# Two attention layers, a graph attention layer and a gated recurrence

A Trainium2 kernel in raw Bass, and a series of changes to it. Each change is traced through the code, then its result is given.

The kernel keeps `x` in SBUF as 64 tiles of 128 rows, handled as 16 chunks of four tiles, and runs an attention phase, a graph attention phase and a recurrence phase over it. In each phase every engine runs its own instruction stream, and semaphores with cumulative counts order the streams. Matrix products issued through `product` take operands split into `hi` and `lo` parts and accumulate three terms per operand pair in PSUM. In the recurrence, `body` runs once per half and works on two chunk buffers, `s.me` and `s.other`. The PSUM tensors `high` and `ring` hold gate sums, transposes and the final transposed state, which `leave` adds into `x`.

## The inputs

The reference program's inputs, by name, type and shape:

~~~text
x: float32 [128, 64, 256]
adj: float32 [64, 64]
L0_gnn_Wq: float32 [256, 256]
L0_gnn_bq: float32 [256]
L0_gnn_Wk: float32 [256, 256]
L0_gnn_bk: float32 [256]
L0_gnn_Wv: float32 [256, 256]
L0_gnn_bv: float32 [256]
L0_gnn_Wo: float32 [256, 256]
L0_gnn_bo: float32 [256]
L1_gnn_w_qkv: float32 [256, 768]
L1_gnn_w_proj: float32 [256, 256]
L1_gnn_b_proj: float32 [256]
L1_gnn_ln_gamma: float32 [256]
L1_gnn_ln_beta: float32 [256]
L2_gnn_W: float32 [256, 256]
L2_gnn_a: float32 [512, 1]
L2_gnn_beta: float32 [1]
L3_gnn_w3_w: float32 [256, 512]
L3_gnn_w3_b: float32 [256]
L3_gnn_u3_w: float32 [256, 256]
L3_gnn_u3_b: float32 [256]
L3_gnn_w4_w: float32 [256, 512]
L3_gnn_w4_b: float32 [256]
L3_gnn_w5_w: float32 [256, 512]
L3_gnn_w5_b: float32 [256]
L3_gnn_u5_w: float32 [256, 256]
L3_gnn_u5_b: float32 [256]
~~~

## The kernel

This version passes the check below. Parts that the changes do not touch are left out, as marked.

~~~python
import concourse.bass as bass
from concourse import mybir
from contextlib import ExitStack
import numpy as np
F32 = mybir.dt.float32
F32R = mybir.dt.float32r
ALU = mybir.AluOpType
ACT = mybir.ActivationFunctionType
AX = mybir.AxisListType
B, N, D = 128, 64, 256
HEADS = 8
HD = D // HEADS
P = 128
EPS = 1e-5
ALPHA = 0.2
TILES = B * N // P
CT = 4
CW = CT * P
CHUNKS = TILES // CT
FT = D // P
BANK = 512
STEPS = 3
MASKED = -3e38
# ... lines 24 to 30 left out
def exists(chunk):
    return not isinstance(chunk, int) or 0 <= chunk < CHUNKS
class Phase(ExitStack):
# ... lines 34 to 37 left out
    def semaphore(self, nc, name):
        self.handles.append(nc.alloc_semaphore(name))
# ... lines 40 to 43 left out
def f32(ap):
    return ap.bitcast(F32)
class Parts:
    def __init__(self, ctx, nc, name, shape):
        self.hi = ctx.enter_context(nc.sbuf_tensor(name + "_hi", shape, F32R))
        self.lo = ctx.enter_context(nc.sbuf_tensor(name + "_lo", shape, F32R))
def product(pe, out, stationary, moving, begins=True, ends=True):
    terms = []
    for s, m in zip(stationary, moving):
        terms += [(s[0], m[0]), (s[0], m[1]), (s[1], m[0])]
    for n, (s, m) in enumerate(terms):
        last = pe.matmul(out, s, m, start=(begins and n == 0),
                         stop=(ends and n == len(terms) - 1))
    return last
# ... lines 58 to 63 left out
def attention_phase(nc, x, ident, psum, layers, first_load):
    scores, ring = psum
    R = P // HD
    T = 2 * CHUNKS
    SCALE = float(np.float32(1.0) / np.sqrt(np.float32(HD)))
    with Phase(nc) as ctx:
        def sb(name, shape, dt=F32):
            return ctx.enter_context(nc.sbuf_tensor(f"at_{name}", shape, dt))
        def sem(name):
            return ctx.semaphore(nc, f"at_{name}")
        names = ["q", "k", "v", "o"]
        parts = [{n: Parts(ctx, nc, f"at{l}_w{n}", [P, FT, D]) for n in names} for l in range(2)]
        stage = sb("stage", [P, len(names), FT, D])
        adj2 = sb("adj2", [P, N])
        masks = [sb("mask0", [P, N]), sb("mask1", [P, N])]
        mask_step = sb("mask_step", [P, N])
        out_bias = [sb("out_bias0", [P, D]), sb("out_bias1", [P, D])]
        col_bias = sb("col_bias", [P, 3, FT])
        bv_rows = sb("bv_rows", [P, FT, P])
        gamma = sb("gamma", [P, D])
        beta = sb("beta", [P, D])
        beta_less_one = sb("beta_less_one", [P, CT, D])
        stats = sb("stats", [P, 2 * CT, 6])
        mean_var = sb("mean_var", [P, 2 * CT, 2])
        var_eps = sb("var_eps", [P, 2 * CT])
        minus_mean = sb("minus_mean", [P, 2 * CT])
        rstd = sb("rstd", [P, 2, 2 * CT])
        shift_by = sb("shift_by", [P, 2, 2 * CT])
        minus_half = sb("minus_half", [P, 2 * CT])
        eps = sb("eps", [P, 2 * CT])
        carrier = sb("carrier", [P, 1])
        hn = sb("hn", [P, CT, D])
        hT = Parts(ctx, nc, "at_hT", [P, FT, CW])
        qT = sb("qT", [P, FT, CW])
# ... lines 98 to 138 left out
        pT_ready = sem("pT_ready")
        pT_copied = sem("pT_copied")
        oT_ready = sem("oT_ready")
        oT_hi_ready = sem("oT_hi_ready")
        oT_lo_ready = sem("oT_lo_ready")
        out_ready = sem("out_ready")
        x_biased = sem("x_biased")
        x_done = sem("x_done")
        o_bn = sem("o_bn")
        o_stats_ready = sem("o_stats_ready")
        o_n_ready = sem("o_n_ready")
        o_scaled = sem("o_scaled")
        x_plus_beta = sem("x_plus_beta")
        x_plus_o = sem("x_plus_o")
        x_final = sem("x_final")
        X_CUTS = [0, 1, 3, CHUNKS]
        w0, w1 = layers
        small = [(adj2[0:N, :], w0["adj"]), (adj2[N:P, :], w0["adj"])]
        small += [(col_bias[:, n, :], load_columns(w0[b])) for n, b in enumerate(("bq", "bk", "bv"))]
        small += [(out_bias[0][:], spread_rows(w0["bo"], P)), (out_bias[1][:], spread_rows(w1["bo"], P))]
        small += [(gamma[:], spread_rows(w1["gamma"], P)), (beta[:], spread_rows(w1["beta"], P))]
        def exists(c):
            return not isinstance(c, int) or 0 <= c < T
        def layer_of(c, lay):
            return c // CHUNKS if isinstance(c, int) else lay
        def in_first(c, lay):
            return exists(c) and layer_of(c, lay) == 0
        def in_second(c, lay):
            return exists(c) and layer_of(c, lay) == 1
        def x_of(c, lay, t, width):
            return x[:, bass.ds((c - layer_of(c, lay) * CHUNKS) * CT + t, width), :]
        def iterations(eng, body, last):
# ... lines 171 to 182 left out
        with nc.Block() as block:
# ... lines 184 to 200 left out
            def _(pool):
# ... lines 202 to 204 left out
                def norms(i, par, lay):
# ... lines 206 to 214 left out
                    if exists(i):
                        wait(pool, hn_ready, i + 1)
                    pool.tensor_tensor(var_eps[:, cols], mean_var[:, cols, 1], eps[:, cols], ALU.add)\
                        .then_inc(rstd_steps, 1)
# ... lines 219 to 226 left out
                def shift(i, par, r):
                    pool.wait_ge(s_max, i * R + r + 1)
                    sr = s[:, par, r, :, :, :].rearrange("p t m k -> p (t m) k")
                    pool.tensor_tensor(sr, sr, mx[:, r, :].unsqueeze(2).to_broadcast([P, CT * 2, N]),
                                       ALU.subtract).then_inc(s_shifted, 1)
                def normalise(i, par, r):
                    pool.wait_ge(p_rtotal, i * R + r + 1)
                    sr = s[:, par, r, :, :, :].rearrange("p t m k -> p (t m) k")
                    pool.tensor_tensor(sr, sr, rtotal[:, r, :].unsqueeze(2).to_broadcast([P, CT * 2, N]),
                                       ALU.mult).then_inc(p_ready, 1)
                def body(i, par, lay):
                    norms(i, par, lay)
                    if exists(i):
                        shift(i, par, 0)
                        shift(i, par, 1)
                    if in_first(i - 1, lay):
                        if isinstance(i, int) and i == 1:
                            pool.wait_ge(bias_ready, 1)
                        pool.wait_ge(hn_ready, i)
                        xc = x_of(i - 1, lay, 0, CT)
                        pool.tensor_tensor(xc, xc, out_bias[0][:].unsqueeze(1).to_broadcast([P, CT, D]),
                                           ALU.add).then_inc(x_biased, 1)
                    if in_second(i - 1, lay):
                        pool.wait_ge(hn_ready, i)
                        if in_second(i - 2, lay):
                            pool.wait_ge(x_plus_beta, 16 * (i - 1 - CHUNKS))
                        pool.dma_start(x_of(i - 1, lay, 0, CT), beta_less_one[:], accum_op=ALU.add)\
                            .then_inc(x_plus_beta, 16)
                    if in_second(i - 3, lay):
                        c = i - 3
                        d = c - CHUNKS
                        op = 1 - par
                        pool.wait_ge(x_done, c * 2 + 2)
                        if not exists(i - 1):
                            pool.wait_ge(x_plus_beta, 16 * CHUNKS)
                        if in_second(i - 4, lay):
                            pool.wait_ge(x_plus_o, 16 * d)
                        pool.dma_start(x_of(c, lay, 0, CT), o[:, op, :, :], accum_op=ALU.add).then_inc(x_plus_o, 16)
                    if exists(i):
                        shift(i, par, 2)
                        shift(i, par, 3)
                    if in_second(i - 3, lay):
                        pool.wait_ge(o_n_ready, d + 1)
                        pool.tensor_tensor(o_n[:, op, :, :], o_n[:, op, :, :],
                                           gamma[:].unsqueeze(1).to_broadcast([P, CT, D]),
                                           ALU.mult).then_inc(o_scaled, 1)
                    if exists(i):
                        for r in range(R):
                            normalise(i, par, r)
                norms(-2, 0, 0)
                iterations(pool, body, 3)
            @block.scalar
            def _(act):
                def normalise(i, par, lay):
                    act.wait_ge(rstd_ready, i + 3)
                    if exists(i + 1):
                        wait(act, xT_ready, (i + 2) * FT)
                    for t in range(CT):
                        last = act.activation(hn[:, t:t + 1, :], x_of(i + 2, lay, t, 1), ACT.Relu,
                                              bias=shift_by[:, par, t:t + 1], scale=rstd[:, par, t:t + 1])
                    last.then_inc(hn_ready, 1)
                def split_high(c):
                    for f in range(FT):
# ... lines 290 to 366 left out
            def _(dve):
# ... lines 368 to 399 left out
                def mask_and_max(i, par, r, lay):
                    dve.wait_ge(s_ready, i + 1)
                    dve.scalar_tensor_tensor(
                        sr(par, r), scores[:, r, :].rearrange("p (a k) -> p a k", k=N), SCALE,
                        masks[layer_of(i, lay)][:].unsqueeze(1).to_broadcast([P, CT * 2, N]),
                        ALU.mult, ALU.add).then_inc(s_masked, 1)
                    dve.wait_ge(s_masked, i * R + r + 1)
                    dve.reduce_max(mx[:, r, :], sr(par, r), AX.X).then_inc(s_max, 1)
# ... lines 408 to 412 left out
                def take_out(c, g, op, lay):
                    dve.wait_ge(out_ready, c * 2 + g + 1)
                    ob = ring[:, 2 + g, :].rearrange("p (t c) -> p t c", t=2)
                    if layer_of(c, lay) == 0:
                        xc = x_of(c, lay, 2 * g, 2)
                        dve.tensor_tensor(xc, xc, ob, ALU.add).then_inc(x_done, 1)
                    else:
                        dve.tensor_tensor(o[:, op, 2 * g:2 * g + 2, :], ob,
                                          out_bias[1][:].unsqueeze(1).to_broadcast([P, 2, D]),
                                          ALU.add).then_inc(x_done, 1)
                def body(i, par, lay):
                    if exists(i + 2):
# ... lines 425 to 428 left out
                    if exists(i + 1):
                        for f in range(FT):
                            dve.wait_ge(hT_hi_ready, (i + 1) * FT + f + 1)
                            dve.tensor_tensor(hT.lo[:, f, :], ring[:, f, :], f32(hT.hi[:, f, :]),
                                              ALU.subtract).then_inc(hT_lo_ready, 1)
                    if exists(i):
                        mask_and_max(i, par, 2, lay)
                    if exists(i - 2):
                        c = i - 2
                        if layer_of(c, lay) == 0:
                            dve.wait_ge(x_biased, c + 1)
                        elif in_second(i - 4, lay):
                            dve.wait_ge(x_plus_o, 16 * (i - 4 - CHUNKS + 1))
                            dve.wait_ge(o_n_ready, i - 4 - CHUNKS + 1)
                        take_out(c, 0, par, lay)
                    if exists(i):
                        mask_and_max(i, par, 3, lay)
                    if exists(i - 2):
                        take_out(i - 2, 1, par, lay)
                    if exists(i - 1):
                        c = i - 1
                        for g in range(2):
                            dve.wait_ge(oT_hi_ready, c * 2 + g + 1)
                            dve.tensor_tensor(
                                oT.lo[:].rearrange("p m (t g q) -> p g t m q", t=CT, g=2)[:, g],
                                ring[:, g, :].rearrange("p (t m q) -> p t m q", t=CT, m=FT),
                                f32(oT.hi[:]).rearrange("p m (t g q) -> p g t m q", t=CT, g=2)[:, g],
                                ALU.subtract).then_inc(oT_lo_ready, 1)
                    if exists(i):
                        for r in range(R):
                            sums(i, par, r)
                    if in_second(i - 2, lay):
                        c = i - 2
                        dve.wait_ge(x_done, c * 2 + 2)
                        o_norm_stats(c, c - CHUNKS, par)
                    if in_second(i - 4, lay):
                        c = i - 4
                        dve.wait_ge(o_scaled, c - CHUNKS + 1)
                        dve.wait_ge(x_plus_o, 16 * (c - CHUNKS + 1))
                        xc = x_of(c, lay, 0, CT)
                        dve.tensor_tensor(xc, xc, o_n[:, par, :, :], ALU.add).then_inc(x_final, 1)
                    if isinstance(i, int) and i == 0:
                        dve.wait_ge(bias_product, 1)
                        dve.tensor_tensor(out_bias[0][:], out_bias[0][:], scores[:, 0, 0:D], ALU.add)\
                            .then_inc(bias_ready, 1)
                    if isinstance(i, int) and i == CHUNKS - 3:
                        split_low(1, range(len(names)))
                    if isinstance(i, int) and i == -1:
                        dve.wait_ge(small_loaded, 16 * len(small))
                        dve.tensor_scalar(mask_step[:], adj2[:], -1.0, 1.0, ALU.mult, ALU.add).then_inc(mask_steps, 1)
                        dve.tensor_scalar(masks[1][:], adj2[:], 0.0, MASKED, ALU.is_equal, ALU.mult)\
                            .then_inc(mask_steps, 1)
                        dve.tensor_scalar(beta_less_one[:], beta[:].unsqueeze(1).to_broadcast([P, CT, D]), 1.0, -1.0,
                                          ALU.mult, ALU.add)
                        dve.wait_ge(mask_steps, 2)
                        dve.tensor_scalar(masks[0][:], mask_step[:], -1e9, None, ALU.mult).then_inc(mask_steps, 1)
                        split_low(0, [3])
                        dve.wait_ge(mask_steps, 3)
                x_stats(0, 0)
                split_low(0, range(3))
                iterations(dve, body, 4)
            @block.tensor
            def _(pe):
                def columns(parts_, m):
                    return [pair(parts_, slice(None), k, slice(m * P, (m + 1) * P)) for k in range(FT)]
                hT_moving = [pair(hT, slice(None), k, slice(None)) for k in range(FT)]
                def scores_of(i):
# ... lines 496 to 504 left out
                    last.then_inc(s_ready, 1)
                def rows_product(stationary, weight, bank, g, signal, hT_split=None):
                    for t in (2 * g, 2 * g + 1):
                        if hT_split is not None and t % 2 == 1:
# ... lines 509 to 513 left out
                def body(i, par, lay):
# ... lines 515 to 536 left out
                    if exists(i + 1):
                        for f in range(FT):
                            if exists(i - 1):
                                pe.wait_ge(pT_copied, (i - 1) * R + f + 1)
                            pe.wait_ge(hn_ready, i + 2)
                            for t in range(CT):
                                last = pe.transpose(ring[:, f, t * P:(t + 1) * P], hn[:, t, f * P:(f + 1) * P], ident[:])
# ... lines 544 to 605 left out
def graph_attention_phase(nc, x, ident, psum, a, next_weights):
    wide, ring = psum
    WX = D + 2
    with Phase(nc) as ctx:
        def sb(name, shape, dt=F32):
            return ctx.enter_context(nc.sbuf_tensor(f"l2_{name}", shape, dt))
        def sem(name):
            return ctx.semaphore(nc, f"l2_{name}")
# ... lines 614 to 676 left out
        BEGIN = 3
# ... lines 678 to 685 left out
        with nc.Block() as block:
            @block.sync
            def _(sp):
# ... lines 689 to 692 left out
                for g in range(2):
                    sp.dma_start(adj2[g * N:(g + 1) * N, :], a["adj"]).then_inc(small_loaded, 16)
                sp.dma_start(beta[:], spread_rows(a["L2_gnn_beta"], P)).then_inc(small_loaded, 16)
                next_weights.load(sp)
            @block.gpsimd
            def _(pool):
# ... lines 699 to 702 left out
                def norm(c, q):
                    pool.wait_ge(stats_ready, c + 1)
                    wait(pool, hn_ready, c - 1)
                    pool.tensor_tensor(var_eps[:], mean_var[:, :, 1], eps[:], ALU.add).then_inc(rstd_steps, 1)
                    pool.tensor_scalar(minus_mean[:], mean_var[:, :, 0], -1.0, 1.0, ALU.mult, ALU.mult)\
                        .then_inc(rstd_steps, 1)
# ... lines 709 to 713 left out
                def body(i, par):
                    if exists(i):
                        pool.wait_ge(e_max, i + 1)
                        pool.tensor_tensor(e[:], e[:], mx[:].unsqueeze(2).to_broadcast([P, CT, N]),
                                           ALU.subtract).then_inc(e_shifted, 1)
                    if exists(i + 3):
                        norm(i + 3, 1 - par)
# ... lines 721 to 724 left out
            def _(act):
                def normalise(c, q):
                    act.wait_ge(rstd_ready, c + 1)
                    wait(act, xT_ready, c * FT)
                    for t in range(CT):
                        last = act.activation(hn[:, t:t + 1, :], x[:, bass.ds(c * CT + t, 1), :], ACT.Relu,
                                              bias=shift_by[:, q, t:t + 1], scale=rstd[:, q, t:t + 1])
                    last.then_inc(hn_ready, 1)
                normalise(0, 0)
                act.wait_ge(wa_steps, 2)
# ... lines 735 to 737 left out
                def body(i, par):
                    if exists(i + 1):
                        for f in range(FT):
                            act.wait_ge(xT_ready, (i + 1) * FT + f + 1)
                            act.activation(hT.hi[:, f, :], ring[:, f, :], ACT.Copy).then_inc(hT_hi_ready, 1)
                    if exists(i - 1):
                        c = i - 1
                        wait(act, x_done, c)
                        for g in range(2):
                            act.wait_ge(agg_ready, c * 2 + g + 1)
                            y = wide[:, 2 + g, 0:2 * D].rearrange("p (t c) -> p t c", t=2)
                            act.activation(y_neg[:, 2 * g:2 * g + 2, :], y, ACT.Relu, scale=-1.0).then_inc(y_read, 1)
                    if exists(i):
                        act.wait_ge(e_shifted, i + 1)
                        act.activation(e[:], e[:], ACT.Exp).then_inc(e_exp, 1)
                    if exists(i - 1):
                        act.wait_ge(y_read, i * 2)
                        act.activation(y_neg[:], y_neg[:], ACT.Exp, scale=-1.0).then_inc(y_exp_ready, 1)
                    if exists(i + 2):
                        normalise(i + 2, par)
                    if exists(i + 1):
                        for t in range(CT):
                            act.wait_ge(hw_ready, (i + 1) * CT + t + 1)
                            act.activation(hw[:, 1 - par, t, :], wide[:, t, 0:WX], ACT.Copy).then_inc(hw_copied, 1)
                iterations(act, body)
            @block.vector
            def _(dve):
                def x_stats(c):
                    wait(dve, rstd_ready, c)
                    for t in range(CT):
                        last = dve.bn_stats(stats[:, t, :], x[:, bass.ds(c * CT + t, 1), :])
                    last.then_inc(bn_done, 1)
                    dve.wait_ge(bn_done, c + 1)
                    dve.memset(carrier[:], 0.0)
                    for t in range(CT):
                        last = dve.bn_aggr(mean_var[:, t, :], stats[:, t, :])
                    last.then_inc(stats_ready, 1)
# ... lines 775 to 789 left out
                dve.tensor_tensor(wa2.lo[:], w_ext[:, :, D + 1:D + 2].to_broadcast([P, FT, P]), f32(wa2.hi[:]),
                                  ALU.subtract).then_inc(w_lo_ready, 1)
                dve.tensor_scalar(beta_ident[:], ident[:], beta[:, 0:1], None, ALU.mult).then_inc(beta_ident_ready, 1)
                dve.wait_ge(beta_ident_ready, 1)
                x_stats(1)
                def body(i, par):
                    if exists(i):
# ... lines 797 to 804 left out
                        dve.wait_ge(e_sum, i + 1)
                        dve.scalar_tensor_tensor(e_lrelu[:], e[:], ALPHA, e[:], ALU.mult, ALU.max).then_inc(e_leaky, 1)
                        dve.wait_ge(e_leaky, i + 1)
                        dve.tensor_tensor(e[:], e_lrelu[:], adj2[:].unsqueeze(1).to_broadcast([P, CT, N]), ALU.mult)\
# ... lines 809 to 816 left out
                    if exists(i - 1):
                        c = i - 1
                        for g in range(2):
                            dve.wait_ge(y_read, c * 2 + g + 1)
                            y = wide[:, 2 + g, 0:2 * D].rearrange("p (t c) -> p t c", t=2)
                            xc = x[:, bass.ds(c * CT + 2 * g, 2), :]
                            dve.scalar_tensor_tensor(xc, y, 0.0, xc, ALU.max, ALU.add).then_inc(x_plus_pos, 1)
                    if exists(i):
                        dve.wait_ge(e_exp, i + 1)
# ... lines 826 to 843 left out
                    if exists(i - 1):
# ... lines 845 to 847 left out
                        xc = x[:, bass.ds(c * CT, CT), :]
                        dve.tensor_tensor(xc, xc, y_neg[:], ALU.add).then_inc(x_done, 1)
                iterations(dve, body)
            @block.tensor
            def _(pe):
                hT_moving = [pair(hT, slice(None), k, slice(None)) for k in range(FT)]
                def transpose_x(c):
                    pe.wait_ge(hn_ready, c + 1)
                    for f in range(FT):
                        for t in range(CT):
# ... lines 858 to 860 left out
                def body(i, par):
                    if exists(i + 1):
                        c = i + 1
                        if isinstance(i, int) and i == -1:
                            pe.wait_ge(w_lo_ready, 2)
                        pe.wait_ge(hT_lo_ready, (c + 1) * FT)
                        for t in range(CT):
                            if exists(i - 1) and t >= 2:
                                pe.wait_ge(x_plus_pos, (i - 1) * 2 + t - 1)
                            stat = [pair(hT, slice(None), k, slice(t * P, (t + 1) * P)) for k in range(FT)]
                            mov = [pair(w, slice(None), k, slice(None)) for k in range(FT)]
                            product(pe, wide[:, t, 0:WX], stat, mov).then_inc(hw_ready, 1)
                        wait(pe, e_sum, c)
                        product(pe, ring[:, 2, :], [pair(wa2, slice(None), k, slice(None)) for k in range(FT)],
                                hT_moving).then_inc(s2_ready, 1)
                    if exists(i):
                        pe.wait_ge(att_ready, i + 1)
                        for t in range(CT):
                            last = pe.transpose(ring[:, 3, t * P:(t + 1) * P],
                                                att[:, t, :, :].rearrange("p g j -> p (g j)"), ident[:])
                        last.then_inc(attT_ready, 1)
                    if exists(i + 2):
                        transpose_x(i + 2)
                    if exists(i):
                        if exists(i + 1):
                            pe.wait_ge(hw_copied, (i + 2) * CT)
                        else:
                            pe.wait_ge(x_plus_pos, i * 2)
                        pe.wait_ge(attT_copied, i + 1)
                        for g in range(2):
                            for t in (2 * g, 2 * g + 1):
                                last = pe.matmul(wide[:, 2 + g, (t % 2) * D:(t % 2 + 1) * D], attT[:, t, :],
                                                 hw[:, par, t, 0:D], start=True, stop=True)
                            last.then_inc(agg_ready, 1)
                iterations(pe, body)
class RecurrenceWeights:
    def __init__(self, nc, ctx, a):
        self.w = ctx.enter_context(nc.sbuf_tensor("l3_w_stage", [P, 3, FT, 2 * D], F32))
        self.u = ctx.enter_context(nc.sbuf_tensor("l3_u_stage", [P, 2, FT, D], F32))
        self.b = ctx.enter_context(nc.sbuf_tensor("l3_b_stage", [P, 5, FT], F32))
        self.w_loaded = ctx.enter_context(nc.semaphore("l3_w_loaded"))
        self.b_loaded = ctx.enter_context(nc.semaphore("l3_b_loaded"))
# ... lines 903 to 912 left out
def recurrence_phase(nc, x, ident, psum, a, weights, out):
    bank_a, bank_b = psum
    ring, high = bank_b, bank_a
    GROUPS = CHUNKS // 2
    HALVES = 2 * STEPS
    with Phase(nc) as ctx:
        def sb(name, shape, dt=F32):
            return ctx.enter_context(nc.sbuf_tensor(f"l3_{name}", shape, dt))
        def sem(name):
            return ctx.semaphore(nc, f"l3_{name}")
# ... lines 923 to 1020 left out
            def h_before(self):
                return h0[self.other] if self.before_step == 0 else h[self.other]
        def halves(eng, body):
            for k in range(HALVES + 1):
                body(Half(0, k))
            with eng.Fori(1, GROUPS - 1) as g:
                for k in range(1, HALVES + 1):
                    body(Half(g, k))
            for k in range(1, HALVES + 1):
                body(Half(GROUPS - 1, k))
        with nc.Block() as block:
# ... lines 1032 to 1043 left out
            def _(pool):
# ... lines 1045 to 1048 left out
                def norm(c):
                    pool.wait_ge(stats_ready, c + 1)
                    wait(pool, hn_ready, c)
                    pool.tensor_tensor(var_eps[:], mean_var[:, :, 1], eps[:], ALU.add).then_inc(rstd_steps, 1)
                    pool.tensor_scalar(minus_mean[:], mean_var[:, :, 0], -1.0, 1.0, ALU.mult, ALU.mult)\
                        .then_inc(rstd_steps, 1)
                    pool.wait_ge(rstd_steps, c * 3 + 2)
                    pool.tensor_tensor(rstd[:], var_eps[:], minus_half[:], ALU.pow).then_inc(rstd_steps, 1)
                    pool.wait_ge(rstd_steps, c * 3 + 3)
                    pool.tensor_tensor(shift_by[:], minus_mean[:], rstd[:], ALU.mult).then_inc(rstd_ready, 1)
                norm(0)
                with pool.Fori(1, CHUNKS) as c:
                    norm(c)
            @block.scalar
            def _(act):
# ... lines 1064 to 1069 left out
                def normalise(c, q):
                    act.wait_ge(rstd_ready, c + 1)
                    for t in range(CT):
                        last = act.activation(hn[q][:, t:t + 1, :], x[:, bass.ds(c * CT + t, 1), :], ACT.Relu,
                                              bias=shift_by[:, t:t + 1], scale=rstd[:, t:t + 1])
                    last.then_inc(hn_ready, 1)
                def enter(c, me):
                    for f in range(FT):
                        act.wait_ge(xT_ready, c * FT + f + 1)
                        act.activation(hp[me].hi[:, f, :], ring[:, 2 + f, :], ACT.Copy)
                        act.activation(h0[me][:, f, :], ring[:, 2 + f, :], ACT.Copy).then_inc(h0_hi_ready, 1)
                def body(s):
                    n = s.n
                    if s.step > 0:
                        for q in range(2):
                            act.wait_ge(tok_ready, (s.later - 2) * 2 + q + 1)
                            act.activation(tok[:, 2 * q:2 * q + 2, :],
                                           ring[:, q, :].rearrange("p (t d) -> p t d", t=2), ACT.Copy)\
                                .then_inc(tok_copied, 1)
                    if not s.first:
                        for m in range(FT):
                            act.wait_ge(z_added, (n - 1) * FT + m + 1)
                            act.activation(z[:, m, :], z[:, m, :], ACT.Sigmoid, bias=bias[:, 0, m:m + 1])\
                                .then_inc(z_done, 1)
                    if not s.last:
                        act.wait_ge(hu_ready, n * FT + 1)
                        act.activation(hu[:, 0, :], ring[:, 2, :], ACT.Copy).then_inc(hu_copied, 1)
                    if not s.first:
                        act.wait_ge(rh_done, n)
                        act.activation(rhp.hi[:], rh[:], ACT.Copy).then_inc(rh_hi_ready, 1)
                    if not s.last:
                        act.wait_ge(hu_ready, (n + 1) * FT)
                        act.activation(hu[:, 1, :], ring[:, 3, :], ACT.Copy).then_inc(hu_copied, 1)
                        for m in range(FT):
                            act.wait_ge(agg_ready, n * FT + m + 1)
                            act.activation(agg.hi[:, m, :], high[:, m, :], ACT.Copy).then_inc(agg_hi_ready, 1)
                    if not s.first:
                        for m in range(FT):
                            act.wait_ge(hv_ready, (n - 1) * FT + m + 1)
                            act.activation(hv[:, m, :], high[:, 2 + m, :], ACT.Tanh, bias=bias[:, 2, m:m + 1])\
                                .then_inc(hv_done, 1)
                    if s.k == 2 and not s.stops:
                        act.wait_ge(agg_ready, (n - 1) * FT)
                        normalise(s.chunk + 2, 0)
                    if s.k == 4 and not s.stops:
                        act.wait_ge(agg_ready, (n - 2) * FT)
                        normalise(s.chunk + 3, 1)
                    if s.enters is not None:
                        enter(s.enters, s.other)
                    for m in range(FT):
                        if not s.first:
                            act.wait_ge(h_done, (n - 1) * FT + m + 1)
                            if s.before_step < STEPS - 1:
                                act.activation(hp[s.other].hi[:, m, :], h[s.other][:, m, :], ACT.Copy)\
                                    .then_inc(h_hi_ready, 1)
                    for m in range(FT):
                        if not s.last:
                            act.wait_ge(r_added, n * FT + m + 1)
                            act.activation(r[:, m, :], r[:, m, :], ACT.Sigmoid, bias=bias[:, 1, m:m + 1])\
                                .then_inc(r_done, 1)
# ... lines 1130 to 1134 left out
            def _(dve):
                def x_stats(c):
                    wait(dve, rstd_ready, c)
                    for t in range(CT):
                        last = dve.bn_stats(stats[:, t, :], x[:, bass.ds(c * CT + t, 1), :])
                    last.then_inc(bn_done, 1)
                    dve.wait_ge(bn_done, c + 1)
                    dve.memset(carrier[:], 0.0)
                    for t in range(CT):
                        last = dve.bn_aggr(mean_var[:, t, :], stats[:, t, :])
                    last.then_inc(stats_ready, 1)
# ... lines 1146 to 1150 left out
                for n, (wb, ub) in enumerate(((0, 3), (1, 3), (2, 4))):
                    dve.tensor_tensor(bias[:, n, :], b_stage[:, wb, :], b_stage[:, ub, :], ALU.add).then_inc(b_ready, 1)
                for n, m in enumerate(mats):
                    dve.wait_ge(wT_hi_ready, n + 1)
# ... lines 1155 to 1157 left out
                def enter(c, me):
                    for f in range(FT):
                        dve.wait_ge(h0_hi_ready, c * FT + f + 1)
                        dve.tensor_tensor(hp[me].lo[:, f, :], ring[:, 2 + f, :], f32(hp[me].hi[:, f, :]),
                                          ALU.subtract).then_inc(h0_lo_ready, 1)
                def leave(c):
                    for q in range(2):
                        dve.wait_ge(final_ready, c * 2 + q + 1)
                        xc = x[:, bass.ds(c * CT + 2 * q, 2), :]
                        dve.tensor_tensor(xc, xc, ring[:, 2 + q, :].rearrange("p (t d) -> p t d", t=2),
                                          ALU.add).then_inc(x_done, 1)
                def body(s):
                    n = s.n
                    old, new = s.h_before(), h[s.other]
                    if not s.first:
                        dve.wait_ge(r_done, n * FT)
                        dve.tensor_tensor(rh[:], r[:], old[:], ALU.mult).then_inc(rh_done, 1)
                        dve.wait_ge(rh_hi_ready, n)
                        dve.tensor_tensor(rhp.lo[:], rh[:], f32(rhp.hi[:]), ALU.subtract).then_inc(rh_lo_ready, 1)
                    if not s.last:
                        for m in range(FT):
                            dve.wait_ge(agg_hi_ready, n * FT + m + 1)
                            dve.tensor_tensor(agg.lo[:, m, :], high[:, m, :], f32(agg.hi[:, m, :]),
                                              ALU.subtract).then_inc(agg_lo_ready, 1)
                    if s.k == 1 and not s.stops:
                        x_stats(s.chunk + 1)
                    if s.k == 3 and not s.stops:
                        x_stats(s.chunk + 2)
                    if not s.first:
                        dve.wait_ge(z_done, n * FT)
                        for m in range(FT):
                            dve.wait_ge(hv_done, (n - 1) * FT + m + 1)
                            dve.tensor_tensor(hv[:, m, :], hv[:, m, :], old[:, m, :], ALU.subtract)\
                                .then_inc(hv_minus_h, 1)
                            dve.wait_ge(hv_minus_h, (n - 1) * FT + m + 1)
                            dve.tensor_tensor(hv[:, m, :], hv[:, m, :], z[:, m, :], ALU.mult).then_inc(hv_gated, 1)
                            dve.wait_ge(hv_gated, (n - 1) * FT + m + 1)
                            dve.tensor_tensor(new[:, m, :], old[:, m, :], hv[:, m, :], ALU.add).then_inc(h_done, 1)
                    if not s.last:
                        dve.wait_ge(hu_copied, (n + 1) * FT)
                        for m in range(FT):
                            dve.wait_ge(r_ready, n * FT + m + 1)
                            dve.tensor_tensor(r[:, m, :], ring[:, m, :], hu[:, m, :], ALU.add).then_inc(r_added, 1)
                    if s.enters is not None:
                        enter(s.enters, s.other)
                    if not s.first and s.before_step < STEPS - 1:
                        for m in range(FT):
                            dve.wait_ge(h_hi_ready, (s.before_later - 1) * FT + m + 1)
                            dve.tensor_tensor(hp[s.other].lo[:, m, :], h[s.other][:, m, :],
                                              f32(hp[s.other].hi[:, m, :]), ALU.subtract).then_inc(h_lo_ready, 1)
                    if not s.last:
                        for m in range(FT):
                            dve.wait_ge(z_ready, n * FT + m + 1)
                            dve.tensor_tensor(z[:, m, :], high[:, m, :], hu[:, m, :], ALU.add).then_inc(z_added, 1)
                    if s.leaves is not None:
                        leave(s.leaves)
                x_stats(1)
                enter(0, 0)
                halves(dve, body)
            @block.tensor
            def _(pe):
                def columns(parts_, m):
                    return [pair(parts_, slice(None), k, slice(m * P, (m + 1) * P)) for k in range(FT)]
                def moving(parts_):
                    return [pair(parts_, slice(None), k, slice(None)) for k in range(FT)]
                def enter(c, q):
                    pe.wait_ge(hn_ready, c + 1)
                    for f in range(FT):
                        for t in range(CT):
                            last = pe.transpose(ring[:, 2 + f, t * P:(t + 1) * P], hn[q][:, t, f * P:(f + 1) * P],
                                                ident[:])
                        last.then_inc(xT_ready, 1)
# ... lines 1230 to 1239 left out
                def body(s):
                    n = s.n
                    if not s.last:
# ... lines 1243 to 1256 left out
                        if s.left is not None:
                            pe.wait_ge(x_done, (s.left + 1) * 2)
                        if s.left_before is not None:
                            pe.wait_ge(x_done, (s.left_before + 1) * 2)
                        if s.left is None and not s.first:
                            pe.wait_ge(hu_copied, n * FT)
                        for m in range(FT):
                            product(pe, ring[:, 2 + m, :], columns(wT["u3"], m), moving(hp[s.me])).then_inc(hu_ready, 1)
                        if s.step > 0:
                            pe.wait_ge(tok_copied, (s.later - 1) * 2)
# ... lines 1267 to 1278 left out
                                .then_inc(hv_ready, 1)
                    if s.enters is not None:
                        pe.wait_ge(hu_copied, (n + 1) * FT)
                        enter(s.enters, s.other)
                    if not s.last:
                        pe.wait_ge(agg_lo_ready, (n + 1) * FT)
                        if s.step == 0 and not s.first:
                            pe.wait_ge(r_added, n * FT)
                        for m in range(FT):
                            product(pe, ring[:, m, :], columns(wT["w4"], m), moving(agg)).then_inc(r_ready, 1)
                        for m in range(FT):
                            product(pe, high[:, m, :], columns(wT["w3"], m), moving(agg)).then_inc(z_ready, 1)
                    if s.leaves is not None:
                        pe.wait_ge(h_done, n * FT)
                        if s.enters is not None:
                            pe.wait_ge(h0_lo_ready, (s.enters + 1) * FT)
                        elif not s.last:
                            pe.wait_ge(hu_copied, (n + 1) * FT)
                        else:
                            pe.wait_ge(x_done, s.leaves * 2)
                        for q in range(2):
                            for t in (2 * q, 2 * q + 1):
                                for f in range(FT):
                                    at = (t % 2) * D + f * P
                                    last = pe.transpose(ring[:, 2 + q, at:at + P],
                                                        h[s.other][:, f, t * P:(t + 1) * P], ident[:])
                            last.then_inc(final_ready, 1)
                    if not s.last:
                        if not s.first:
                            pe.wait_ge(hv_done, n * FT)
                        for m in range(FT):
                            product(pe, high[:, 2 + m, :], columns(wT["w5"], m), moving(agg), ends=False)
                enter(0, 0)
                halves(pe, body)
def build(nc, a, out):
    with ExitStack() as ctx:
        x = ctx.enter_context(nc.sbuf_tensor("x", [P, TILES, D], F32))
        ident = ctx.enter_context(nc.sbuf_tensor("ident", [P, P], F32))
        scores = ctx.enter_context(nc.psum_tensor("scores", [P, 4, BANK], F32))
        ring = ctx.enter_context(nc.psum_tensor("ring", [P, 4, BANK], F32))
        ident_steps = ctx.enter_context(nc.semaphore("ident_steps"))
        ctx.enter_context(nc.allow_non_contiguous_dma(reason="small transposed and replicated loads"))
        with nc.Block() as block:
            @block.gpsimd
# ... lines 1323 to 1342 left out
INPUTS = ["x", "adj", "L0_gnn_Wq", "L0_gnn_bq", "L0_gnn_Wk", "L0_gnn_bk", "L0_gnn_Wv", "L0_gnn_bv",
# ... lines 1344 to 1347 left out
def kernel(**inputs):
# ... lines 1349 to 1354 left out
    for name in INPUTS:
        v = np.ascontiguousarray(inputs[name])
        arrays[f"in_{name}"] = v
        handles[name] = nc.dram_tensor(f"in_{name}", v.shape, mb.dt.from_np(v.dtype), kind="ExternalInput").ap()
    out = nc.dram_tensor("out_x", (B, N, D), mb.dt.float32, kind="ExternalOutput").ap()
# ... lines 1360 to 1363 left out
~~~

## The check

Each version is built for the chip and then run in the instruction-level simulator with its race detector on. The run must end, and the outputs must be finite and agree with the reference within bounds. A version can fail by a data race (a PSUM bank conflict among them), a semaphore race, a deadlock, NaN or inf, wrong values, a read of memory that it has not written, or a refusal by the build. The simulator fills memory that was never written with NaN and refuses most reads of bytes that still belong to an earlier tile.

## Change 1, to the kernel above

This one passes the check and is taken as given; a later change starts from it.

~~~diff
--- before.py
+++ after.py
@@ -82,7 +82,7 @@
         bv_rows = sb("bv_rows", [P, FT, P])
         gamma = sb("gamma", [P, D])
         beta = sb("beta", [P, D])
-        beta_less_one = sb("beta_less_one", [P, CT, D])
+        beta_less_one = sb("beta_less_one", [P, D])
         stats = sb("stats", [P, 2 * CT, 6])
         mean_var = sb("mean_var", [P, 2 * CT, 2])
         var_eps = sb("var_eps", [P, 2 * CT])
@@ -148,7 +148,7 @@
         o_stats_ready = sem("o_stats_ready")
         o_n_ready = sem("o_n_ready")
         o_scaled = sem("o_scaled")
-        x_plus_beta = sem("x_plus_beta")
+        o_ln_ready = sem("o_ln_ready")
         x_plus_o = sem("x_plus_o")
         x_final = sem("x_final")
         X_CUTS = [0, 1, 3, CHUNKS]
@@ -246,22 +246,13 @@
                         xc = x_of(i - 1, lay, 0, CT)
                         pool.tensor_tensor(xc, xc, out_bias[0][:].unsqueeze(1).to_broadcast([P, CT, D]),
                                            ALU.add).then_inc(x_biased, 1)
-                    if in_second(i - 1, lay):
-                        pool.wait_ge(hn_ready, i)
-                        if in_second(i - 2, lay):
-                            pool.wait_ge(x_plus_beta, 16 * (i - 1 - CHUNKS))
-                        pool.dma_start(x_of(i - 1, lay, 0, CT), beta_less_one[:], accum_op=ALU.add)\
-                            .then_inc(x_plus_beta, 16)
                     if in_second(i - 3, lay):
                         c = i - 3
                         d = c - CHUNKS
                         op = 1 - par
+                        xc = x_of(c, lay, 0, CT)
                         pool.wait_ge(x_done, c * 2 + 2)
-                        if not exists(i - 1):
-                            pool.wait_ge(x_plus_beta, 16 * CHUNKS)
-                        if in_second(i - 4, lay):
-                            pool.wait_ge(x_plus_o, 16 * d)
-                        pool.dma_start(x_of(c, lay, 0, CT), o[:, op, :, :], accum_op=ALU.add).then_inc(x_plus_o, 16)
+                        pool.tensor_tensor(xc, xc, o[:, op, :, :], ALU.add).then_inc(x_plus_o, 1)
                     if exists(i):
                         shift(i, par, 2)
                         shift(i, par, 3)
@@ -273,6 +264,14 @@
                     if exists(i):
                         for r in range(R):
                             normalise(i, par, r)
+                    if in_second(i - 3, lay):
+                        c = i - 3
+                        d = c - CHUNKS
+                        op = 1 - par
+                        pool.wait_ge(o_scaled, d + 1)
+                        pool.tensor_tensor(o_n[:, op, :, :], o_n[:, op, :, :],
+                                           beta_less_one[:].unsqueeze(1).to_broadcast([P, CT, D]),
+                                           ALU.add).then_inc(o_ln_ready, 1)
                 norms(-2, 0, 0)
                 iterations(pool, body, 3)
             @block.scalar
@@ -438,7 +437,7 @@
                         if layer_of(c, lay) == 0:
                             dve.wait_ge(x_biased, c + 1)
                         elif in_second(i - 4, lay):
-                            dve.wait_ge(x_plus_o, 16 * (i - 4 - CHUNKS + 1))
+                            dve.wait_ge(x_plus_o, i - 4 - CHUNKS + 1)
                             dve.wait_ge(o_n_ready, i - 4 - CHUNKS + 1)
                         take_out(c, 0, par, lay)
                     if exists(i):
@@ -463,8 +462,8 @@
                         o_norm_stats(c, c - CHUNKS, par)
                     if in_second(i - 4, lay):
                         c = i - 4
-                        dve.wait_ge(o_scaled, c - CHUNKS + 1)
-                        dve.wait_ge(x_plus_o, 16 * (c - CHUNKS + 1))
+                        dve.wait_ge(o_ln_ready, c - CHUNKS + 1)
+                        dve.wait_ge(x_plus_o, c - CHUNKS + 1)
                         xc = x_of(c, lay, 0, CT)
                         dve.tensor_tensor(xc, xc, o_n[:, par, :, :], ALU.add).then_inc(x_final, 1)
                     if isinstance(i, int) and i == 0:
@@ -478,8 +477,7 @@
                         dve.tensor_scalar(mask_step[:], adj2[:], -1.0, 1.0, ALU.mult, ALU.add).then_inc(mask_steps, 1)
                         dve.tensor_scalar(masks[1][:], adj2[:], 0.0, MASKED, ALU.is_equal, ALU.mult)\
                             .then_inc(mask_steps, 1)
-                        dve.tensor_scalar(beta_less_one[:], beta[:].unsqueeze(1).to_broadcast([P, CT, D]), 1.0, -1.0,
-                                          ALU.mult, ALU.add)
+                        dve.tensor_scalar(beta_less_one[:], beta[:], 1.0, -1.0, ALU.mult, ALU.add)
                         dve.wait_ge(mask_steps, 2)
                         dve.tensor_scalar(masks[0][:], mask_step[:], -1e9, None, ALU.mult).then_inc(mask_steps, 1)
                         split_low(0, [3])
@@ -1168,6 +1166,8 @@
                                           ALU.add).then_inc(x_done, 1)
                 def body(s):
                     n = s.n
+                    if s.left is not None:
+                        leave(s.left)
                     old, new = s.h_before(), h[s.other]
                     if not s.first:
                         dve.wait_ge(r_done, n * FT)
@@ -1209,7 +1209,7 @@
                         for m in range(FT):
                             dve.wait_ge(z_ready, n * FT + m + 1)
                             dve.tensor_tensor(z[:, m, :], high[:, m, :], hu[:, m, :], ALU.add).then_inc(z_added, 1)
-                    if s.leaves is not None:
+                    if s.k == 0 and s.leaves is not None:
                         leave(s.leaves)
                 x_stats(1)
                 enter(0, 0)
~~~

## Change 2, to the kernel above

~~~diff
--- before.py
+++ after.py
@@ -1288,6 +1288,10 @@
                             product(pe, ring[:, m, :], columns(wT["w4"], m), moving(agg)).then_inc(r_ready, 1)
                         for m in range(FT):
                             product(pe, high[:, m, :], columns(wT["w3"], m), moving(agg)).then_inc(z_ready, 1)
+                        if not s.first:
+                            pe.wait_ge(hv_done, n * FT)
+                        for m in range(FT):
+                            product(pe, high[:, 2 + m, :], columns(wT["w5"], m), moving(agg), ends=False)
                     if s.leaves is not None:
                         pe.wait_ge(h_done, n * FT)
                         if s.enters is not None:
@@ -1303,11 +1307,6 @@
                                     last = pe.transpose(ring[:, 2 + q, at:at + P],
                                                         h[s.other][:, f, t * P:(t + 1) * P], ident[:])
                             last.then_inc(final_ready, 1)
-                    if not s.last:
-                        if not s.first:
-                            pe.wait_ge(hv_done, n * FT)
-                        for m in range(FT):
-                            product(pe, high[:, 2 + m, :], columns(wT["w5"], m), moving(agg), ends=False)
                 enter(0, 0)
                 halves(pe, body)
 def build(nc, a, out):
~~~

The change moves the tensor engine's opening `w5` products into `high[:, 2 + m, :]`, with their `hv_done` wait, ahead of the final transposes that signal `final_ready`. Two things are to be checked: whether `hv_done` can reach `n * FT` without anything the tensor engine issues after that wait, and whether the partial sums in `high[:, 2 + m, :]` stay intact across the transposes until their group is closed.

The moved wait is `pe.wait_ge(hv_done, n * FT)`. The scalar engine raises `hv_done` once per Tanh, FT = 2 times in each half but the first, so 2n is the full count for half n. In its stream the Tanhs stand directly behind the `agg.hi` copies and wait only for `hv_ready`, up to n * FT. The tensor engine has already passed `pe.wait_ge(agg_lo_ready, (n + 1) * FT)`, which rests on those copies, and its `.then_inc(hv_ready, 1)` stands above `if s.enters is not None:`. Nothing issued after the wait is needed.

The products go to `high[:, 2 + m, :]` with `ends=False`; the transposes go to `ring[:, 2 + q, :]`. `ring, high = bank_b, bank_a` makes these two tensors, and each index selects 512 fp32 values, one 2 KiB bank. The Trainium skill's PSUM page says a group's first matmul clears status bits only in the bank it writes. The open sums in banks 2 and 3 of `high` therefore keep their data and bits. `leave` still finds its `final_ready`, because no awaited Tanh waits for the `leave` of its own half.

Verdict: it passes the check.

Result: the version passed the check.

## Change 3, on top of change 2

~~~diff
--- before.py
+++ after.py
@@ -1168,6 +1168,8 @@
                                           ALU.add).then_inc(x_done, 1)
                 def body(s):
                     n = s.n
+                    if s.left is not None:
+                        leave(s.left)
                     old, new = s.h_before(), h[s.other]
                     if not s.first:
                         dve.wait_ge(r_done, n * FT)
~~~

The change adds a `leave(s.left)` call at the start of the vector engine's recurrence `body`, with the `leave(s.leaves)` call at its end unchanged. Two things are to be checked: whether each chunk's rows of `x` receive `ring[:, 2 + q, :]` exactly once, and whether the counts of `x_done` match the chunk that each tensor-engine wait on it stands for.

`leave(c)` adds `ring[:, 2 + q, :]` into two tiles of `x` for each q and raises `x_done` twice. In the version it starts from, only the closing `leave(s.leaves)` does so. The tensor engine's `pe.wait_ge(x_done, (s.left + 1) * 2)` guards its products into `ring[:, 2 + m, :]`, above that half's own transposes, so `s.left` is the chunk the preceding half already left.

For chunk 0, one body ends with `leave(0)` and the next opens with `leave(0)`. The opening call waits for `final_ready` at 1, which already holds. Its first addition reads the two tiles of `xc` that the closing call's first addition wrote. `final_ready` counts transposes, not vector writes, and no `x_done` wait stands between. The Trainium skill's VectorE page says queue order alone does not make such a read safe: this is a data race on `x`.

The counts fail too: chunk 0 leaves `x_done` at 4, the value that stands for chunk 1, and its rows get a second addition, from banks that `x_done` at 2 already lets the tensor engine overwrite, which harms a chip as well. The racing read of chunk 0 comes before any wait for chunk 1.

Verdict: it fails with a data race.

Result: the version failed with a data race.

~~~text
RaceCondition: Single-core race (core 0)
READ(x) without proper synchronization with prior op WRITE(x) which is DVE instruction #1692, but this READ is only synchronized with DVE instructions through #1689.
Prior Instruction I-10005 : DVE TensorTensor wait:S[l3_final_ready]>=1 out=[dt.float32@x_set:[[16384, 128], [1, 512]]] in=[dt.float32@x_set:[[16384, 128], [1, 512]], dt.float32@ring_set+1024:[[2048, 128], [1, 512]]] op=AluOpType.add  update:S[l3_x_done]++1
Current Instruction I-10009 : DVE TensorTensor wait:S[l3_final_ready]>=1 out=[dt.float32@x_set:[[16384, 128], [1, 512]]] in=[dt.float32@x_set:[[16384, 128], [1, 512]], dt.float32@ring_set+1024:[[2048, 128], [1, 512]]] op=AluOpType.add  update:S[l3_x_done]++1
~~~

## Change 4, on top of change 1

~~~diff
--- before.py
+++ after.py
@@ -1288,6 +1288,10 @@
                             product(pe, ring[:, m, :], columns(wT["w4"], m), moving(agg)).then_inc(r_ready, 1)
                         for m in range(FT):
                             product(pe, high[:, m, :], columns(wT["w3"], m), moving(agg)).then_inc(z_ready, 1)
+                        if not s.first:
+                            pe.wait_ge(hv_done, n * FT)
+                        for m in range(FT):
+                            product(pe, high[:, 2 + m, :], columns(wT["w5"], m), moving(agg), ends=False)
                     if s.leaves is not None:
                         pe.wait_ge(h_done, n * FT)
                         if s.enters is not None:
@@ -1303,11 +1307,6 @@
                                     last = pe.transpose(ring[:, 2 + q, at:at + P],
                                                         h[s.other][:, f, t * P:(t + 1) * P], ident[:])
                             last.then_inc(final_ready, 1)
-                    if not s.last:
-                        if not s.first:
-                            pe.wait_ge(hv_done, n * FT)
-                        for m in range(FT):
-                            product(pe, high[:, 2 + m, :], columns(wT["w5"], m), moving(agg), ends=False)
                 enter(0, 0)
                 halves(pe, body)
 def build(nc, a, out):
~~~

The change issues the opening `w5` products and their `hv_done` wait before the final transposes, in a version whose vector engine calls `leave` for some chunks at the start of the next `body`. Two things are to be checked: whether `high[:, 2 + m, :]` has been read by the Tanh activations before the products overwrite it, and whether the waits on `hv_done`, `h_done`, `final_ready` and `x_done` form no cycle.

Each Tanh reads `high[:, 2 + m, :]` and carries `.then_inc(hv_done, 1)`, two per half except the first. The count n * FT is therefore reached only when both Tanhs of half n have completed. The moved products still stand behind `pe.wait_ge(hv_done, n * FT)`, so both banks have been read before the first product writes either.

In half n the tensor engine now waits for `agg_lo_ready`, `hv_done`, then `h_done`. The Tanhs follow the `agg.hi` copies on which `agg_lo_ready` rests, and need `hv_ready`, signalled above `if s.enters is not None:`. The vector engine raises `h_done` from `z_done` and `hv_done`, both scalar work needing no final transpose of this half.

`leave(s.left)` opens the vector body and needs `final_ready` from an earlier half, since `pe.wait_ge(x_done, (s.left + 1) * 2)` stands above this half's transposes. The closing `leave(s.leaves)` follows all other vector work of its half and needs `final_ready`, which the tensor engine reaches without it. Each of these waits points to work issued earlier, and no circle closes.

Verdict: it passes the check.

Result: the version passed the check.
